# A change to a kernel

A Trainium2 kernel in Tile for eight cores. Each change is traced through the code before it is run; then its result is given, and at the end why.

## The inputs

From the reference program:

~~~python
kernel_name = 'mk_decoder_postln_d1_seqx_r4_f066ce'
~~~

The reference program's inputs, by name, type and shape, before any split over the cores:

~~~text
x: bfloat16 [8, 512, 256]
ctx_1024: bfloat16 [8, 512, 256]
L0_attn_Wq: bfloat16 [256, 256]
L0_attn_bq: bfloat16 [256]
L0_attn_Wk: bfloat16 [256, 256]
L0_attn_bk: bfloat16 [256]
L0_attn_Wv: bfloat16 [256, 256]
L0_attn_bv: bfloat16 [256]
L0_attn_Wp: bfloat16 [256, 256]
L0_attn_bp: bfloat16 [256]
L0_xattn_W_Q: bfloat16 [16, 256, 64]
L0_xattn_W_K: bfloat16 [16, 256, 64]
L0_xattn_W_V: bfloat16 [16, 256, 64]
L0_xattn_W_O: bfloat16 [16, 64, 256]
L0_xattn_b_Q: bfloat16 [16, 64]
L0_xattn_b_K: bfloat16 [16, 64]
L0_xattn_b_V: bfloat16 [16, 64]
L0_xattn_b_O: bfloat16 [256]
L0_ffn_Wg: bfloat16 [8, 256]
L0_ffn_W1: bfloat16 [8, 512, 256]
L0_ffn_b1: bfloat16 [8, 512]
L0_ffn_W2: bfloat16 [8, 512, 256]
L0_ffn_b2: bfloat16 [8, 512]
L0_ffn_W3: bfloat16 [8, 256, 512]
L0_ffn_b3: bfloat16 [8, 256]
~~~

## The kernel

This version passes the check below.

~~~python
import concourse.bass as bass
import concourse.tile as tile
from concourse import mybir
BF = mybir.dt.bfloat16
F32 = mybir.dt.float32
I32 = mybir.dt.int32
I16 = mybir.dt.int16
ALU = mybir.AluOpType
ACT = mybir.ActivationFunctionType
AX = mybir.AxisListType
ET = mybir.EngineType
ALL8 = ("core_a", "core_b", "hbm")
RG = [list(range(8))]
MAGIC = 1.5 * 2.0**20
def input_shard_spec():
    return {
        "x": (ALL8, None, None),
        "ctx_1024": (ALL8, None, None),
        "L0_xattn_W_Q": (ALL8, None, None),
        "L0_xattn_W_K": (ALL8, None, None),
        "L0_xattn_W_V": (ALL8, None, None),
        "L0_ffn_W1": (ALL8, None, None),
        "L0_ffn_W2": (ALL8, None, None),
        "L0_ffn_W3": (ALL8, None, None),
    }
def kernel(tc, ins, outs):
    nc = tc.nc
    with (
        tc.sbuf_pool(name="cst", bufs=1) as cst,
        tc.sbuf_pool(name="wk", bufs=2) as wk,
        tc.psum_pool(name="pp", bufs=2) as pp,
        tc.manual_schedule(engines={ET.PE, ET.Activation, ET.DVE, ET.Pool}),
    ):
        body(tc, nc, ins, outs[0], cst, wk, pp)
def body(tc, nc, ins, out, cst, wk, pp):
    V, S, G, T = nc.vector, nc.scalar, nc.gpsimd, nc.tensor
    def big(name, shape=(128, 2, 512)):
        return pp.tile(list(shape), F32, name=name, tag="big", bufs=2)
    def mm(name, shape=(128, 512), dt=F32):
        return pp.tile(list(shape), dt, name=name, tag="mm", bufs=2)
    def zb(name, shape=(128, 512), dt=F32):
        return pp.tile(list(shape), dt, name=name, tag="z", bufs=2)
    def tmpf(name, shape=(128, 512), dt=F32):
        return wk.tile(list(shape), dt, name=name, tag="tmpf", bufs=4)
    ident = cst.tile([128, 128], BF, name="ident")
    G.memset(ident[:], 0.0)
    G.affine_select(out=ident[:], in_=ident[:], compare_op=ALU.not_equal, fill=1.0, base=0,
                    pattern=[[-1, 128]], channel_multiplier=1)
    wqkv_sh = cst.tile([128, 3, 2, 2, 64], BF, name="wqkv_sh")
    x_nat = cst.tile([128, 4, 256], BF, name="x_nat")
    ctx_nat = cst.tile([128, 4, 256], BF, name="ctx_nat", tag="ctxy")
    wa = cst.tile([128, 2, 4, 256], BF, name="wa")
    w12n = cst.tile([128, 2, 4, 256], BF, name="w12n", tag="acc")
    w3n = cst.tile([128, 2, 512], BF, name="w3n")
    wo = cst.tile([128, 8, 256], BF, name="wo")
    bfree = cst.tile([1, 4, 256], BF, name="bfree")
    brow = cst.tile([82, 128], BF, name="brow")
    bkn = cst.tile([8, 128], BF, name="bkn")
    wgn = cst.tile([8, 256], BF, name="wgn")
    b3n = cst.tile([8, 256], BF, name="b3n")
    def ldw(q, i, n):
        q.dma_start(out=wqkv_sh[:, i], in_=ins[f"L0_xattn_W_{n}"].rearrange("h (ko p) d -> p h ko d", p=128))
    def lda(q, i, n):
        q.dma_start(out=wa[:, :, i, :], in_=ins[f"L0_attn_W{n}"].rearrange("(o p) d -> p o d", p=128))
    ldw(nc.sync, 0, "K")
    nc.scalar.dma_start(out=x_nat[:], in_=ins["x"][0].rearrange("(o p) d -> p o d", p=128))
    ldw(nc.sync, 1, "V")
    ldw(nc.scalar, 2, "Q")
    lda(nc.sync, 0, "k")
    lda(nc.scalar, 1, "v")
    nc.sync.dma_start(out=ctx_nat[:], in_=ins["ctx_1024"][0].rearrange("(o p) d -> p o d", p=128))
    S.preload_act_table_set("exp_and_others")
    lda(nc.sync, 2, "q")
    nc.sync.dma_start(out=bkn[:], in_=ins["L0_xattn_b_K"].rearrange("(j a) d -> j (a d)", a=2))
    lda(nc.sync, 3, "p")
    wz = cst.tile([128, 512], BF, name="wz")
    V.memset(wz[:], 0.0)
    ones = cst.tile([1, 128], BF, name="ones")
    V.memset(ones[:], 1.0)
    mhalf = cst.tile([128, 4], F32, name="mhalf")
    V.memset(mhalf[:], -0.5)
    def fill(ap, n):
        for i in range(n):
            T.matmul(ap, lhsT=wz[:, 0:128], rhs=wz[:], start=True, stop=True)
    def tpose(dst, blocks, cp, ps):
        for i, b in enumerate(blocks):
            T.transpose(ps[:, i, :], b, ident[:])
        cp(dst, ps[:, :len(blocks), :])
    def tp8(name, alloc):
        return alloc(name, (128, 8, 128), BF)
    vcopy = lambda o, i: V.tensor_copy(o, i)
    scopy = lambda o, i: S.copy(o, i)
    w8 = cst.tile([128, 3, 2, 2, 64], BF, name="w8")
    wall = cst.tile([128, 8, 768], BF, name="wall")
    c8 = cst.tile([128, 4, 256], BF, name="c8")
    bdmask = cst.tile([128, 128], F32, name="bdmask")
    kv_ps = []
    with tc.collective(replica_groups=RG, shared_outs=[wall[:]], sems=1, stream="a") as cc:
        G.dma_start(out=bfree[:, 0, :], in_=ins["L0_attn_bk"][:].unsqueeze(0))
        G.dma_start(out=bfree[:, 1, :], in_=ins["L0_attn_bv"][:].unsqueeze(0))
        G.dma_start(out=brow[80:82, :], in_=ins["L0_attn_bq"].rearrange("(o p) -> o p", p=128))
        G.dma_start(out=bfree[:, 2, :], in_=ins["L0_attn_bp"][:].unsqueeze(0))
        G.dma_start(out=brow[64:72, :], in_=ins["L0_xattn_b_Q"].rearrange("(j a) d -> j (a d)", a=2))
        G.dma_start(out=brow[72:80, :], in_=ins["L0_xattn_b_V"].rearrange("(j a) d -> j (a d)", a=2))
        G.dma_start(out=brow[0:32, :], in_=ins["L0_ffn_b1"].rearrange("e (o p) -> (e o) p", p=128))
        G.dma_start(out=brow[32:64, :], in_=ins["L0_ffn_b2"].rearrange("e (o p) -> (e o) p", p=128))
        G.memset(bdmask[:], 1.0)
        G.affine_select(out=bdmask[:], in_=bdmask[:], compare_op=ALU.is_ge, fill=0.0, base=0,
                        pattern=[[-16, 8], [0, 16]], channel_multiplier=1)
        G.affine_select(out=bdmask[:], in_=bdmask[:], compare_op=ALU.is_ge, fill=0.0, base=15,
                        pattern=[[16, 8], [0, 16]], channel_multiplier=-1)
        e8 = tmpf("r8e", (128, 3, 256), BF)
        t8 = wk.tile([128, 1024], F32, name="r8t", bufs=1)
        for w in range(3):
            src = wqkv_sh[:, w].rearrange("p h k d -> p (h k d)")
            t = t8[:, w * 256:(w + 1) * 256]
            V.tensor_scalar(e8[:, w].bitcast(I16), src.bitcast(I16), 0x7F80, None, op0=ALU.bitwise_and)
            V.tensor_scalar(e8[:, w], e8[:, w], 2.0**-6, MAGIC, op0=ALU.max, op1=ALU.mult)
            V.tensor_tensor(t, src, e8[:, w], op=ALU.add)
            V.tensor_tensor(w8[:, w].rearrange("p k h d -> p h k d"), t.rearrange("p (h k d) -> p h k d", h=2, k=2),
                            e8[:, w].rearrange("p (h k d) -> p h k d", h=2, k=2), op=ALU.subtract)
        inc = cc.remote_dma_broadcast_einops(wall[:], w8[:].rearrange("p w k h d -> p (w k h d)"), remote_sem=cc.sems[0], repeat="R p f -> S p R f")
        for tl in (w12n[:, 0, 0, 0:1], w12n[:, 1, 0, 0:1], w3n[:, 0, 0:1], wo[:, 0, 0:1]):
            G.memset(tl, 0.0)
        for i in range(2):
            nc.sync.dma_start(out=w12n[:, i], in_=ins[f"L0_ffn_W{i + 1}"][0].rearrange("(o p) h -> p o h", p=128))
        nc.sync.dma_start(out=w3n[:], in_=ins["L0_ffn_W3"][0].rearrange("(o p) f -> p o f", p=128))
        nc.sync.dma_start(out=wo[:], in_=ins["L0_xattn_W_O"].rearrange("h d m -> (h d) m").rearrange("(o p) m -> p o m", p=128))
        csrc = ctx_nat[:].rearrange("p a b -> p (a b)")
        ec = wk.tile([128, 1024], BF, name="r8c", bufs=1)
        V.tensor_scalar(ec[:].bitcast(I16), csrc.bitcast(I16), 0x7F80, None, op0=ALU.bitwise_and)
        V.tensor_scalar(ec[:], ec[:], 2.0**-6, MAGIC, op0=ALU.max, op1=ALU.mult)
        G.tensor_tensor(t8[:], csrc, ec[:], op=ALU.add)
        G.tensor_tensor(c8[:].rearrange("p a b -> p (a b)"), t8[:], ec[:], op=ALU.subtract)
        G.dma_start(out=wgn[:], in_=ins["L0_ffn_Wg"][:])
        G.dma_start(out=b3n[:], in_=ins["L0_ffn_b3"][:])
        G.dma_start(out=bfree[:, 3, :], in_=ins["L0_xattn_b_O"][:].unsqueeze(0))
        cc.wait_inc(cc.sems[0], inc, acquire=[wall[:]])
    wallv = wall[:].rearrange("p r (w k c) -> p r w k c", w=3, k=2)
    wt = cst.tile([128, 24, 128], BF, name="wt")
    wmoe = cst.tile([128, 8, 24, 128], BF, name="wmoe")
    xT = cst.tile([128, 2, 4, 128], BF, name="xT")
    pre = big("pre")
    kvps = [(zb("kps0", (128, 2, 256)), big("vps0", (128, 2, 256))), (zb("kps1", (128, 2, 256)), big("vps1", (128, 2, 256)))]
    fill(pre[:, 0, :], 6)
    for tg in range(2):
        tpose(xT[:, :, tg * 2:tg * 2 + 2, :], [x_nat[:, to, o * 128:(o + 1) * 128] for o in range(2) for to in (2 * tg, 2 * tg + 1)],
              lambda d, p: S.copy(d, p.rearrange("p (a b) c -> p a b c", a=2)), mm("xtp", (128, 4, 128), BF))
    xTv = xT[:].rearrange("p a b c -> p a (b c)")
    fill(pre[:, 0, :], 2)
    kvn = cst.tile([128, 4, 2, 256], BF, name="kvn")
    bcol = cst.tile([128, 82], F32, name="bcol")
    for tg in range(2):
        pk, pv_ = kvps[tg]
        for w, pb in ((0, pk), (1, pv_)):
            for i in range(2):
                to = tg * 2 + i
                for o in range(2):
                    T.matmul(pb[:, i, :], lhsT=xT[:, o, to, :], rhs=wa[:, o, w, :], start=(o == 0), stop=False)
                T.matmul(pb[:, i, :], lhsT=ones[:], rhs=bfree[:, w, :], start=False, stop=True)
        ek = tmpf("ek", (128, 2, 256))
        S.activation(ek[:], pk[:], ACT.Exp)
        rk = tmpf("rk", (128, 2, 256))
        S.activation(rk[:], pk[:], ACT.Relu)
        V.tensor_copy(kvn[:, tg * 2:tg * 2 + 2, 1, :], pv_[:])
        V.scalar_tensor_tensor(kvn[:, tg * 2:tg * 2 + 2, 0, :], in0=ek[:], scalar=1.0, in1=rk[:], op0=ALU.min, op1=ALU.add)
        if tg == 0:
            bps = zb("bps", (128, 82), BF)
            T.transpose(bps[:], brow[:], ident[:82, :82])
            V.tensor_copy(bcol[:], bps[:])
    bkc = cst.tile([128, 8], F32, name="bkc")
    qT1 = cst.tile([128, 2, 512], BF, name="qT1")
    qe = []
    for m in range(2):
        ps = mm("qps")
        for o in range(2):
            T.matmul(ps[:], lhsT=wa[:, o, 2, m * 128:(m + 1) * 128], rhs=xTv[:, o, :], start=(o == 0), stop=(o == 1))
        qe.append((tmpf("eq"), tmpf("rq"), ps))
    V.tensor_scalar(qe[1][1][:], qe[1][2][:], bcol[:, 81:82], 0.0, op0=ALU.add, op1=ALU.max)
    S.activation(qe[0][0][:], qe[0][2][:], ACT.Exp, bias=bcol[:, 80:81])
    S.activation(qe[0][1][:], qe[0][2][:], ACT.Relu, bias=bcol[:, 80:81])
    S.activation(qe[1][0][:], qe[1][2][:], ACT.Exp, bias=bcol[:, 81:82])
    pre = big("pre")
    fill(pre[:, 0, :], 2)
    kvbd = cst.tile([128, 2, 128], BF, name="kvbd")
    bkp = mm("bkp", (128, 8), BF)
    T.transpose(bkp[:], bkn[:], ident[:8, :8])
    S.copy(bkc[:], bkp[:])
    for m in range(2):
        ps = big("bdps", (128, 128))
        for to in range(4):
            T.matmul(ps[:], lhsT=kvn[:, to, 0, m * 128:(m + 1) * 128], rhs=kvn[:, to, 1, m * 128:(m + 1) * 128], start=(to == 0), stop=(to == 3))
        V.tensor_tensor(kvbd[:, m, :], ps[:], bdmask[:], op=ALU.mult)
    for m in range(2):
        V.scalar_tensor_tensor(qT1[:, m, :], in0=qe[m][0][:], scalar=1.0, in1=qe[m][1][:], op0=ALU.min, op1=ALU.add)
    x1 = cst.tile([128, 4, 256], F32, name="x1")
    x8 = cst.tile([128, 4, 256], BF, name="x8")
    x8T = [cst.tile([128, 2, 2, 128], BF, name=f"x8T{h}") for h in range(2)]
    a1s = []
    oT1 = cst.tile([128, 2, 2, 256], BF, name="oT1")
    for h in range(2):
        ps = zb("a1ps", (128, 2, 256))
        a1s.append(ps)
        T.matmul(ps[:], lhsT=ones[:], rhs=bfree[:, 2:3, :].to_broadcast([1, 2, 256]), start=True, stop=False)
        for i in range(2):
            T.matmul(ps[:, i, :], lhsT=ident[:], rhs=x_nat[:, h * 2 + i, :], start=False, stop=False)
    c8T = cst.tile([128, 2, 512], BF, name="c8T")
    kT = cst.tile([128, 8, 512], BF, name="kT", tag="every0")
    vv = cst.tile([128, 4, 16, 65], BF, name="vv", tag="every1")
    G.memset(vv[:, :, :, 64:65], 1.0)
    def kproj(j):
        ps = mm("kps")
        for o in range(2):
            T.matmul(ps[:], lhsT=wallv[:, j, 0, o, :], rhs=c8T[:, o, :], start=(o == 0), stop=(o == 1))
        S.activation(kT[:, j, :], ps[:], ACT.Identity, bias=bkc[:, j:j + 1])
    def vproj(to, g, cp):
        ps = mm("vps")
        for o in range(2):
            T.matmul(ps[:], lhsT=c8T[:, o, to * 128:(to + 1) * 128], rhs=wallv[:, 4 * g:4 * g + 4, 1, o, :], start=(o == 0), stop=(o == 1))
        cp(vv[:, to, 8 * g:8 * g + 8, 0:64], ps[:].rearrange("p (b c) -> p b c", c=64))
    def ln_stats(srcs):
        n = len(srcs)
        mv = wk.tile([128, n, 2], F32, name="lnmv", bufs=3)
        for i, s in enumerate(srcs):
            st = wk.tile([128, 6], F32, name="lnst", bufs=4)
            V.bn_stats(out=st[:], in_=s)
            V.bn_aggr(out=mv[:, i, :], in_=st[:])
        rs = wk.tile([128, n], F32, name="lnrs", bufs=3)
        V.tensor_scalar(rs[:], mv[:, :, 1], 1e-5, None, op0=ALU.add)
        G.tensor_tensor(rs[:], rs[:], mhalf[:, :n], op=ALU.pow)
        return mv, rs
    def ln_apply(dst, s, st, i):
        V.tensor_scalar(dst, s, st[0][:, i, 0:1], st[1][:, i:i + 1], op0=ALU.subtract, op1=ALU.mult)
    def ln1a(h):
        return ln_stats([a1s[h][:, i, :] for i in range(2)])
    def ln1b(h, st, pool):
        sl = slice(h * 2, h * 2 + 2)
        e = tmpf("x8e", (128, 2, 256))
        t = tmpf("x8t", (128, 2, 256))
        for i in range(2):
            ln_apply(x1[:, h * 2 + i, :], a1s[h][:, i, :], st, i)
            yield
        V.tensor_scalar(e[:].bitcast(I32), x1[:, sl, :].bitcast(I32), 0x7F800000, None, op0=ALU.bitwise_and)
        yield
        V.tensor_scalar(e[:], e[:], 2.0**-6, MAGIC, op0=ALU.max, op1=ALU.mult)
        yield
        for E, i in ((V, 0), (G if pool else V, 1)):
            E.tensor_tensor(t[:, i], x1[:, h * 2 + i, :], e[:, i], op=ALU.add)
            E.tensor_tensor(x8[:, h * 2 + i, :], t[:, i], e[:, i], op=ALU.subtract)
            yield
    def x8tr(h):
        tpose(x8T[h][:].rearrange("p a b c -> p (a b) c"), [x8[:, h * 2 + i, o * 128:(o + 1) * 128] for o in range(2) for i in range(2)],
              vcopy, mm("x8p", (128, 4, 128), BF))
    def wtr(i, cp):
        if i < 2:
            blocks = [w12n[:, i, fo, ho * 128:(ho + 1) * 128] for ho in range(2) for fo in range(4)]
        else:
            blocks = [w3n[:, ho, fo * 128:(fo + 1) * 128] for fo in range(4) for ho in range(2)]
        tpose(wt[:, i * 8:i * 8 + 8, :], blocks, cp, tp8("wtp", mm))
    for h in range(2):
        po = [mm("o1ps", (128, 256)) for m in range(2)]
        for m in range(2):
            T.matmul(po[m][:], lhsT=kvbd[:, m, :], rhs=qT1[:, m, h * 256:(h + 1) * 256], start=True, stop=True)
        V.tensor_copy(oT1[:, h, 0, :], po[0][:])
        S.copy(oT1[:, h, 1, :], po[1][:])
        if h == 0:
            ps = tp8("ctp", mm)
            for i, (o, to) in enumerate((o, to) for o in range(2) for to in range(4)):
                T.transpose(ps[:, i, :], c8[:, to, o * 128:(o + 1) * 128], ident[:])
            S.copy(c8T[:].rearrange("p a (b c) -> p (a b) c", c=128), ps[:])
        for i in range(2):
            for m in range(2):
                T.matmul(a1s[h][:, i, :], lhsT=oT1[:, h, m, i * 128:(i + 1) * 128], rhs=wa[:, m, 3, :], start=False, stop=(m == 1 and i == 1))
    st0 = ln1a(0)
    st1 = ln1a(1)
    kproj(0)
    kproj(1)
    with tc.collective(replica_groups=RG, shared_outs=[wmoe[:]], sems=1, stream="b") as cc:
        for _ in ln1b(0, st0, True):
            pass
        for i in range(3):
            wtr(i, scopy)
        vproj(0, 0, scopy)
        x8tr(0)
        inc = cc.remote_dma_broadcast_einops(wmoe[:].rearrange("p r a b -> p r (a b)"), wt[:].rearrange("p a b -> p (a b)"),
                                             remote_sem=cc.sems[0], repeat="R p f -> S p R f")
        cc.wait_inc(cc.sems[0], inc, acquire=[wmoe[:]])
    qT = [cst.tile([128, 8, 256], BF, name=f"qT{h}") for h in range(2)]
    zT = [cst.tile([128, 8, 2, 128], BF, name=f"zT{h}") for h in range(2)]
    pTs = {}
    OFF = {0: 0, 1: 256, 2: 512, 3: 768}
    def qproj(h, j, onact=False):
        ps = mm("qxps", (128, 256))
        for o in range(2):
            T.matmul(ps[:], lhsT=wallv[:, j, 2, o, :], rhs=x8T[h][:, o], start=(o == 0), stop=(o == 1))
        if onact:
            S.activation(qT[h][:, j, :], ps[:], ACT.Identity, bias=bcol[:, 64 + j:65 + j])
        else:
            V.tensor_scalar(qT[h][:, j, :], ps[:], bcol[:, 64 + j:65 + j], None, op0=ALU.add)
    def score(h, j, g):
        if g == h * 0:
            pTs[h, j] = wk.tile([128, 2, 384 + 512 * h], BF, name="pT", tag=f"pT{h}", bufs=4 - h)
        pT = pTs[h, j]
        diag = g == h
        n = 384 if diag else 512
        lo = g * 512
        ps = big("sps")
        for b in range(2):
            kt = g * 2 + b
            q0 = 128 if diag and b else 0
            for hh in range(2):
                T.matmul(ps[:, hh, b * 256:b * 256 + 256 - q0], lhsT=kT[64 * hh:64 * hh + 64, j, kt * 128:kt * 128 + 128],
                         rhs=qT[h][64 * hh:64 * hh + 64, j, q0:256], start=True, stop=True)
        S.activation(pT[:, :, lo:lo + n], ps[:, :, :n], ACT.Exp, scale=0.125)
        if diag:
            blk = pT[:, :, lo:lo + n].rearrange("p h (b c) -> p h b c", c=128)[:, :, 0::2, :]
            G.affine_select(out=blk, in_=blk, compare_op=ALU.is_ge, fill=0.0, base=0, pattern=[[0, 2], [0, 2], [1, 128]], channel_multiplier=-1)
    zn = [cst.tile([128, 2, 1024], BF, name=f"zn{h}") for h in range(2)]
    rall = [cst.tile([128, 8, 4, 1], F32, name=f"rall{h}") for h in range(2)]
    def pv(h, j):
        pT = pTs[h, j]
        zps = zb("zps", (128, 2, 2, 65))
        for qt in range(2):
            for hh in range(2):
                for kt in range(2 * h + qt + 1):
                    o = OFF[kt] + (qt * 128 if kt != 2 * h + 1 else 0)
                    T.matmul(zps[:, qt, hh, :], lhsT=pT[:, hh, o:o + 128], rhs=vv[:, kt, 2 * j + hh, :],
                             start=(kt == 0), stop=(kt == 2 * h + qt))
        zf = zps[:].rearrange("p a b c -> p (a b) c")
        V.reciprocal(rall[h][:, j], zf[:, :, 64:65])
        V.tensor_tensor(zn[h][:, :, j * 128:(j + 1) * 128].rearrange("p a (b c) -> p a b c", c=64), zps[:, :, :, 0:64],
                        rall[h][:, j].rearrange("p (a b) c -> p a b c", a=2).to_broadcast([128, 2, 2, 64]), op=ALU.mult)
    def ztr(h, jp):
        ps = zb("ztp", (128, 2, 2, 128), BF)
        for p in range(2):
            j = 2 * jp + p
            for qt in range(2):
                T.transpose(ps[:, p, qt, :], zn[h][:, qt, j * 128:(j + 1) * 128], ident[:])
        for p in range(2):
            j = 2 * jp + p
            V.tensor_scalar(zT[h][:, j], ps[:, p], bcol[:, 72 + j:73 + j], None, op0=ALU.add)
    x2b = cst.tile([128, 4, 256], BF, name="x2b")
    x2T = [cst.tile([128, 2, 2, 128], BF, name=f"x2T{h}") for h in range(2)]
    acc = cst.tile([128, 4, 256], F32, name="acc", tag="acc")
    comb = cst.tile([128, 4, 8], F32, name="comb")
    lst = [cst.tile([1, 10], I32, name=f"lst{h}") for h in range(2)]
    use = [cst.tile([1, 8], I32, name=f"use{h}") for h in range(2)]
    dsc = cst.tile([1, 8], F32, name="dsc")
    G.iota(dsc[:], pattern=[[1, 8]], base=2**23, channel_multiplier=0, allow_small_or_imprecise_dtypes=True)
    n16 = cst.tile([128, 1], BF, name="n16")
    G.memset(n16[:], 16.0)
    wgT = cst.tile([128, 2, 8], BF, name="wgT")
    def consts():
        gps = mm("gps", (128, 2, 8), BF)
        for o in range(2):
            T.transpose(gps[:, o, :], wgn[:, o * 128:(o + 1) * 128], ident[:8, :8])
        V.tensor_copy(wgT[:], gps[:])
    def post(h):
        sl = slice(h * 2, h * 2 + 2)
        pb = mm("ops", (128, 2, 256))
        r = tmpf("res1", (128, 2, 256))
        for i in range(2):
            for j in range(8):
                T.matmul(pb[:, i, :], lhsT=zT[h][:, j, i, :], rhs=wo[:, j, :], start=(j == 0), stop=False)
                if j == 3 or (j == 7 and i == 0):
                    if j == 7:
                        T.matmul(pb[:, i, :], lhsT=ones[:], rhs=bfree[:, 3, :], start=False, stop=True)
                    yield
        T.matmul(pb[:, 1, :], lhsT=ones[:], rhs=bfree[:, 3, :], start=False, stop=True)
        V.tensor_tensor(r[:], pb[:], x1[:, sl, :], op=ALU.add)
        st = ln_stats([r[:, i, :] for i in range(2)])
        yield
        for i in range(2):
            ln_apply(x2b[:, h * 2 + i, :], r[:, i, :], st, i)
        yield
        tpose(x2T[h][:].rearrange("p a b c -> p (a b) c"), [x2b[:, h * 2 + i, o * 128:(o + 1) * 128] for o in range(2) for i in range(2)],
              scopy, mm("x2p", (128, 4, 128), BF))
        yield
        ps = mm("gps2", (128, 2, 8))
        for i in range(2):
            for o in range(2):
                T.matmul(ps[:, i, :], lhsT=x2T[h][:, o, i, :], rhs=wgT[:, o, :], start=(o == 0), stop=(o == 1))
        lg = wk.tile([128, 2, 8], F32, name="lg", bufs=1)
        V.tensor_copy(lg[:], ps[:])
        m8 = wk.tile([128, 2, 8], F32, name="m8", bufs=1)
        for i in range(2):
            V.max(out=m8[:, i, :], in_=lg[:, i, :])
        ge = wk.tile([128, 2, 8], F32, name="ge", bufs=1)
        V.tensor_tensor(ge[:], lg[:], m8[:, :, 1:2].to_broadcast([128, 2, 8]), op=ALU.is_ge)
        act = wk.tile([128, 8], BF, name="act", bufs=1)
        V.tensor_tensor(act[:], ge[:, 0, :], ge[:, 1, :], op=ALU.max)
        yield
        cnt = mm("cnt", (1, 8))
        T.matmul(cnt[:], lhsT=n16[:], rhs=act[:], start=True, stop=True)
        key = wk.tile([1, 8], F32, name="key", bufs=1)
        k8 = wk.tile([1, 8], F32, name="k8", bufs=1)
        V.scalar_tensor_tensor(key[:], in0=cnt[:], scalar=16.0, in1=dsc[:], op0=ALU.min, op1=ALU.add)
        V.max(out=k8[:], in_=key[:])
        V.tensor_scalar(lst[h][:, 0:8], k8[:].bitcast(I32), 7, None, op0=ALU.bitwise_and)
        V.tensor_scalar(use[h][:], k8[:].bitcast(I32), 16, None, op0=ALU.bitwise_and)
        yield
        md = wk.tile([128, 2, 1], F32, name="md", bufs=1)
        V.tensor_tensor(md[:], m8[:, :, 0:1], m8[:, :, 1:2], op=ALU.add)
        d8 = wk.tile([128, 2, 8], F32, name="d8", bufs=1)
        V.scalar_tensor_tensor(d8[:], in0=md[:].to_broadcast([128, 2, 8]), scalar=-0.5, in1=lg[:], op0=ALU.mult, op1=ALU.add)
        S.activation(d8[:], d8[:], ACT.Tanh)
        V.tensor_scalar(d8[:], d8[:], 0.5, 0.5, op0=ALU.mult, op1=ALU.add)
        V.tensor_tensor(comb[:, sl, :], d8[:], ge[:], op=ALU.mult)
        cb = wk.tile([128, 2, 8], BF, name="cb", bufs=1)
        V.tensor_copy(cb[:], comb[:, sl, :])
        yield
        cps2 = mm("cps2", (8, 2, 128), BF)
        for i in range(2):
            T.transpose(cps2[:, i, :], cb[:, i, :], ident[:])
        cT = wk.tile([8, 2, 128], BF, name="cT", bufs=1)
        V.tensor_copy(cT[:], cps2[:])
        yield
        bp3 = mm("bps3", (128, 2, 256))
        for i in range(2):
            T.matmul(bp3[:, i, :], lhsT=cT[:, i, :], rhs=b3n[:], start=True, stop=True)
        for i in range(2):
            V.scalar_tensor_tensor(acc[:, h * 2 + i, :], in0=r[:, i, :], scalar=st[1][:, i:i + 1], in1=bp3[:, i, :], op0=ALU.mult, op1=ALU.add)
        yield
        nact = wk.tile([1, 2], F32, name="nact", bufs=1)
        wgt = wk.tile([1, 9], F32, name="wgt", bufs=1)
        cum = wk.tile([1, 8], F32, name="cum", bufs=1)
        num = wk.tile([1, 8], F32, name="num", bufs=1)
        G.memset(wgt[:, 8:9], 0.0)
        G.tensor_copy(wgt[:, 0:8], use[h][:])
        G.tensor_copy(cum[:], use[h][:])
        G.tensor_copy(num[:], lst[h][:, 0:8])
        G.memset(wgt[:, 0:3], 16.0)
        G.tensor_tensor(wgt[:, 0:8], wgt[:, 0:8], wgt[:, 1:9], op=ALU.subtract)
        G.tensor_tensor(num[:], wgt[:, 0:8], num[:], op=ALU.mult)
        G.tensor_tensor(cum[:, 0:4], cum[:, 0:4], cum[:, 4:8], op=ALU.add)
        G.tensor_tensor(cum[:, 0:2], cum[:, 0:2], cum[:, 2:4], op=ALU.add)
        G.tensor_tensor(nact[:, 0:1], cum[:, 0:1], cum[:, 1:2], op=ALU.add)
        G.tensor_tensor(num[:, 0:4], num[:, 0:4], num[:, 4:8], op=ALU.add)
        G.tensor_tensor(num[:, 0:2], num[:, 0:2], num[:, 2:4], op=ALU.add)
        G.tensor_tensor(nact[:, 1:2], num[:, 0:1], num[:, 1:2], op=ALU.add)
        G.tensor_scalar(lst[h][:, 8:10], nact[:], 1 / 16, None, op0=ALU.mult)
        yield
    def step(g):
        next(g, None)
    l1 = ln1b(1, st1, True)
    kproj(2)
    qproj(0, 0)
    qproj(0, 1, True)
    vproj(1, 0, scopy)
    score(0, 0, 0)
    step(l1)
    step(l1)
    qproj(0, 2)
    score(0, 1, 0)
    kproj(3)
    K = lambda j: (lambda: kproj(j))
    VP = lambda t, g: (lambda: vproj(t, g, scopy))
    units = [[K(4)], [K(5)], [VP(0, 1)], [VP(1, 1), K(6)], [K(7)], [VP(2, 0)], [VP(3, 0)], [VP(2, 1), VP(3, 1)]]
    for j in range(8):
        for u in units[j]:
            u()
        if j + 2 < 8:
            score(0, j + 2, 0)
        if j + 3 < 8:
            qproj(0, j + 3)
        pv(0, j)
        if j < 4:
            step(l1)
        if j == 5:
            consts()
        if j == 6:
            x8tr(1)
        if j % 2 == 0 and j:
            ztr(0, j // 2 - 1)
    for j in range(2):
        qproj(1, j)
    score(1, 0, 0)
    ztr(0, 3)
    score(1, 0, 1)
    pa = post(0)
    slots = {(0, 1): 1, (1, 0): 1, (1, 1): 1, (2, 0): 1, (3, 0): 1, (4, 0): 1, (5, 0): 1, (5, 1): 1, (6, 0): 1, (7, 1): 1}
    for j in range(8):
        if j + 1 < 8:
            score(1, j + 1, 0)
        if j + 2 < 8:
            qproj(1, j + 2)
        for _ in range(slots.get((j, 0), 0)):
            step(pa)
        if j + 1 < 8:
            score(1, j + 1, 1)
        if j:
            pv(1, j - 1)
        if j > 2 and j % 2:
            ztr(1, (j - 3) // 2)
        for _ in range(slots.get((j, 1), 0)):
            step(pa)
    dm = wk.tile([128, 1], F32, name="dm", bufs=1)
    S.activation(dm[:], pTs[1, 7][:, 0, 0:1], ACT.Silu)
    ENG = [ET.PE, ET.Activation, ET.DVE]
    WHY = "the count less one and the expert numbers are 0 to 7 by their making"
    def load(ap, mx, engines=None):
        _, vals = nc.values_load_multi_w_load_instructions(ap, engines=engines or ENG, min_val=0, max_val=mx, skip_runtime_bounds_check_because=WHY)
        return vals
    b1v = bcol[:, 0:32].rearrange("p (e f) -> p e f", f=4)
    b2v = bcol[:, 32:64].rearrange("p (e f) -> p e f", f=4)
    hT = [cst.tile([128, 256], BF, name=f"hT{i}") for i in range(4)]
    def up(h, e, fo, hook=None):
        gvp = (mm if fo % 2 else big)("gvp", (128, 2, 256))
        for w in range(2):
            for o in range(2):
                T.matmul(gvp[:, w, :], lhsT=wmoe[:, bass.ds(e, 1), w * 8 + o * 4 + fo, :].rearrange('p a b -> p (a b)'), rhs=x2T[h][:, o], start=(o == 0), stop=(o == 1))
        if hook is not None:
            hook()
        s = wk.tile([128, 256], BF, name="sil", bufs=3)
        S.activation(s[:], gvp[:, 0, :], ACT.Silu, bias=b1v[:, bass.ds(e, 1), fo])
        if fo == 1:
            v = wk.tile([128, 256], BF, name="vlin", bufs=2)
            S.activation(v[:], gvp[:, 1, :], ACT.Identity, bias=b2v[:, bass.ds(e, 1), fo])
            G.tensor_tensor(hT[fo][:], v[:], s[:], op=ALU.mult)
        else:
            V.scalar_tensor_tensor(hT[fo][:], in0=gvp[:, 1, :], scalar=b2v[:, bass.ds(e, 1), fo], in1=s[:], op0=ALU.add, op1=ALU.mult)
    def down(e, eo, fo, i, s=None):
        T.matmul(eo[:, i if s is None else s, :], lhsT=hT[fo][:, i * 128:(i + 1) * 128], rhs=wmoe[:, bass.ds(e, 1), 16 + fo * 2:18 + fo * 2, :].rearrange('p e a b -> p (e a b)'), start=(fo == 0 and (s is not None or i == 0)), stop=(fo == 3 and (s is not None or i == 1)))
    def combine(h, e, eo, i, s=None):
        to = h * 2 + i
        V.scalar_tensor_tensor(acc[:, to, :], in0=eo[:, i if s is None else s, :], scalar=comb[:, to, bass.ds(e, 1)], in1=acc[:, to, :], op0=ALU.mult, op1=ALU.add)
    def stage(cur, prev, hooks={}):
        if prev is not None:
            eo = zb("eo", (128, 2, 256))
        for fo in range(4):
            if prev is not None:
                for i in range(2):
                    down(prev[1], eo, fo, i)
                if fo == 3:
                    for i in range(2):
                        combine(prev[0], prev[1], eo, i)
            if cur is not None:
                up(cur[0], cur[1], fo, hooks.get(fo))
    def last(h, e):
        eo = [zb("eo", (128, 1, 256)) for i in range(2)]
        for i in range(2):
            for fo in range(4):
                down(e, eo[i], fo, i, 0)
            combine(h, e, eo[i], i, 0)
    def uses(h):
        return load(use[h][0:1, 3:5], 16, mybir.ALL_ENGINES)
    def rest_of(h, u, e2, e3):
        with tc.If(u[0] > 0):
            stage((h, e3), (h, e2))
            with tc.If(u[1] > 0):
                (n,) = load(lst[h][0:1, 8:9], 8, mybir.ALL_ENGINES)
                with tc.For_i(4, n, iteration_sync="reg_based") as k:
                    e = load(lst[h][0:1, bass.ds(k - 1, 2)], 7)
                    stage((h, e[1]), (h, e[0]))
    y = cst.tile([128, 4, 256], BF, name="y", tag="ctxy")
    every = [cst.tile([128, 8, 512], BF, name=f"every{h}", tag=f"every{h}") for h in range(2)]
    def fin(h, cc):
        st = ln_stats([acc[:, h * 2 + i, :] for i in range(2)])
        yield
        for i in range(2):
            ln_apply(y[:, h * 2 + i, :], acc[:, h * 2 + i, :], st, i)
        yield cc.remote_dma_broadcast_einops(every[h][:], y[:, h * 2:h * 2 + 2, :].rearrange("p a b -> p (a b)"), remote_sem=cc.sems[0], repeat="R p f -> S p R f")
    def store(h):
        for i in range(2):
            t0 = h * 256 + i * 128
            nc.sync.dma_start(out=out[:, t0:t0 + 128, :].rearrange("r p d -> p r d"), in_=every[h][:, :, i * 256:(i + 1) * 256])
    va = load(lst[0][0:1, 0:4], 7)
    pc = post(1)
    st_ = lambda: step(pc)
    sa = lambda: step(pa)
    st2 = lambda: (st_(), st_())
    stage((0, va[0]), None, {0: lambda: pv(1, 7), 1: lambda: (ztr(1, 3), step(pa)), 2: st2, 3: st2})
    with tc.collective(replica_groups=RG, shared_outs=[every[0][:]], sems=1, stream="a") as cc:
        stage((0, va[1]), (0, va[0]), {0: lambda: [None for _ in pa], 3: st_})
        ua = uses(0)
        stage((0, va[2]), (0, va[1]), {0: st_, 1: st_, 3: st_})
        (ea,) = load(lst[0][0:1, 9:10], 7)
        rest_of(0, ua, va[2], va[3])
        vb = load(lst[1][0:1, 0:4], 7)
        fa = fin(0, cc)
        stage((1, vb[0]), (0, ea), {0: st_, 1: st_, 2: st_, 3: st_})
        incs = []
        stage((1, vb[1]), (1, vb[0]), {0: lambda: step(fa), 3: lambda: incs.append(next(fa))})
        ub = uses(1)
        cc.wait_inc(cc.sems[0], incs[0], acquire=[every[0][:]])
    with tc.collective(replica_groups=RG, shared_outs=[every[1][:]], sems=1, stream="b") as cc:
        store(0)
        stage((1, vb[2]), (1, vb[1]))
        (eb,) = load(lst[1][0:1, 9:10], 7)
        rest_of(1, ub, vb[2], vb[3])
        last(1, eb)
        fb = fin(1, cc)
        step(fb)
        inc = next(fb)
        cc.wait_inc(cc.sems[0], inc, acquire=[every[1][:]])
    store(1)
~~~

## The check

Each version is built for the chip and then run in the instruction-level simulator with its race detector on. The run must end, and the outputs must be finite and agree with the reference within bounds. A version can fail by a data race, a semaphore race, a deadlock, NaN or inf, wrong values, a read of memory that it has not written, or a refusal by the build. The simulator fills memory that was never written with NaN and refuses most reads of bytes that still belong to an earlier tile. Tile gives a tile its slot at its first write; tiles of one tag take their slots in the order in which the code first writes them, while other ready work may be reordered; a deadlock over slots is found when the kernel is built. The race detector takes semaphore waits and drains, with what follows from them, as order. Queue order serves between TensorE's matmuls and transposes, except in the row-tile case below; on another engine it does not order a compute instruction's write after an earlier compute instruction's read, whatever the distance. It also counts as data races, when nothing orders them, two engines on one PSUM bank and 32-partition quadrant, reads included; two matmuls from different row tiles of one tiling mode into one bank and quadrant; and two Pool instructions in which different Q7 cores both read or both write the same 16 partitions, the cores being counted from each operand's start partition. A wait on an engine's compute instruction covers its earlier compute instructions. Most reads of SBUF or PSUM bytes last written under another tensor's name are refused, padding included.

## Change 1, to the kernel above

~~~diff
--- before.py
+++ after.py
@@ -47,9 +47,9 @@
     G.affine_select(out=ident[:], in_=ident[:], compare_op=ALU.not_equal, fill=1.0, base=0,
                     pattern=[[-1, 128]], channel_multiplier=1)
     wqkv_sh = cst.tile([128, 3, 2, 2, 64], BF, name="wqkv_sh")
-    x_nat = cst.tile([128, 4, 256], BF, name="x_nat")
+    x_nat = cst.tile([128, 4, 256], BF, name="x_nat", tag="x_nat")
     ctx_nat = cst.tile([128, 4, 256], BF, name="ctx_nat", tag="ctxy")
-    wa = cst.tile([128, 2, 4, 256], BF, name="wa")
+    wa = cst.tile([128, 2, 4, 256], BF, name="wa", tag="wa")
     w12n = cst.tile([128, 2, 4, 256], BF, name="w12n", tag="acc")
     w3n = cst.tile([128, 2, 512], BF, name="w3n")
     wo = cst.tile([128, 8, 256], BF, name="wo")
@@ -91,7 +91,7 @@
     vcopy = lambda o, i: V.tensor_copy(o, i)
     scopy = lambda o, i: S.copy(o, i)
     w8 = cst.tile([128, 3, 2, 2, 64], BF, name="w8")
-    wall = cst.tile([128, 8, 768], BF, name="wall")
+    wall = cst.tile([128, 8, 768], BF, name="wall", tag="wall")
     c8 = cst.tile([128, 4, 256], BF, name="c8")
     bdmask = cst.tile([128, 128], F32, name="bdmask")
     kv_ps = []
@@ -139,7 +139,7 @@
     wallv = wall[:].rearrange("p r (w k c) -> p r w k c", w=3, k=2)
     wt = cst.tile([128, 24, 128], BF, name="wt")
     wmoe = cst.tile([128, 8, 24, 128], BF, name="wmoe")
-    xT = cst.tile([128, 2, 4, 128], BF, name="xT")
+    xT = cst.tile([128, 2, 4, 128], BF, name="xT", tag="xT")
     pre = big("pre")
     kvps = [(zb("kps0", (128, 2, 256)), big("vps0", (128, 2, 256))), (zb("kps1", (128, 2, 256)), big("vps1", (128, 2, 256)))]
     fill(pre[:, 0, :], 6)
@@ -148,7 +148,7 @@
               lambda d, p: S.copy(d, p.rearrange("p (a b) c -> p a b c", a=2)), mm("xtp", (128, 4, 128), BF))
     xTv = xT[:].rearrange("p a b c -> p a (b c)")
     fill(pre[:, 0, :], 2)
-    kvn = cst.tile([128, 4, 2, 256], BF, name="kvn")
+    kvn = cst.tile([128, 4, 2, 256], BF, name="kvn", tag="kvn")
     bcol = cst.tile([128, 82], F32, name="bcol")
     for tg in range(2):
         pk, pv_ = kvps[tg]
@@ -205,8 +205,8 @@
         for i in range(2):
             T.matmul(ps[:, i, :], lhsT=ident[:], rhs=x_nat[:, h * 2 + i, :], start=False, stop=False)
     c8T = cst.tile([128, 2, 512], BF, name="c8T")
-    kT = cst.tile([128, 8, 512], BF, name="kT", tag="every0")
-    vv = cst.tile([128, 4, 16, 65], BF, name="vv", tag="every1")
+    kT = cst.tile([128, 8, 512], BF, name="kT")
+    vv = cst.tile([128, 4, 16, 65], BF, name="vv")
     G.memset(vv[:, :, :, 64:65], 1.0)
     def kproj(j):
         ps = mm("kps")
@@ -218,14 +218,15 @@
         for o in range(2):
             T.matmul(ps[:], lhsT=c8T[:, o, to * 128:(to + 1) * 128], rhs=wallv[:, 4 * g:4 * g + 4, 1, o, :], start=(o == 0), stop=(o == 1))
         cp(vv[:, to, 8 * g:8 * g + 8, 0:64], ps[:].rearrange("p (b c) -> p b c", c=64))
-    def ln_stats(srcs):
+    def ln_stats(srcs, mv=None, rs=None):
         n = len(srcs)
-        mv = wk.tile([128, n, 2], F32, name="lnmv", bufs=3)
+        if mv is None:
+            mv = wk.tile([128, n, 2], F32, name="lnmv", bufs=3)
+            rs = wk.tile([128, n], F32, name="lnrs", bufs=3)
         for i, s in enumerate(srcs):
             st = wk.tile([128, 6], F32, name="lnst", bufs=4)
             V.bn_stats(out=st[:], in_=s)
             V.bn_aggr(out=mv[:, i, :], in_=st[:])
-        rs = wk.tile([128, n], F32, name="lnrs", bufs=3)
         V.tensor_scalar(rs[:], mv[:, :, 1], 1e-5, None, op0=ALU.add)
         G.tensor_tensor(rs[:], rs[:], mhalf[:, :n], op=ALU.pow)
         return mv, rs
@@ -286,7 +287,7 @@
                                              remote_sem=cc.sems[0], repeat="R p f -> S p R f")
         cc.wait_inc(cc.sems[0], inc, acquire=[wmoe[:]])
     qT = [cst.tile([128, 8, 256], BF, name=f"qT{h}") for h in range(2)]
-    zT = [cst.tile([128, 8, 2, 128], BF, name=f"zT{h}") for h in range(2)]
+    zT = [cst.tile([128, 8, 2, 128], BF, name=f"zT{h}", tag=("kvn", "zT1")[h]) for h in range(2)]
     pTs = {}
     OFF = {0: 0, 1: 256, 2: 512, 3: 768}
     def qproj(h, j, onact=False):
@@ -315,7 +316,7 @@
         if diag:
             blk = pT[:, :, lo:lo + n].rearrange("p h (b c) -> p h b c", c=128)[:, :, 0::2, :]
             G.affine_select(out=blk, in_=blk, compare_op=ALU.is_ge, fill=0.0, base=0, pattern=[[0, 2], [0, 2], [1, 128]], channel_multiplier=-1)
-    zn = [cst.tile([128, 2, 1024], BF, name=f"zn{h}") for h in range(2)]
+    zn = [cst.tile([128, 2, 1024], BF, name=f"zn{h}", tag=("wa", "zn1")[h]) for h in range(2)]
     rall = [cst.tile([128, 8, 4, 1], F32, name=f"rall{h}") for h in range(2)]
     def pv(h, j):
         pT = pTs[h, j]
@@ -344,7 +345,7 @@
     acc = cst.tile([128, 4, 256], F32, name="acc", tag="acc")
     comb = cst.tile([128, 4, 8], F32, name="comb")
     lst = [cst.tile([1, 10], I32, name=f"lst{h}") for h in range(2)]
-    use = [cst.tile([1, 8], I32, name=f"use{h}") for h in range(2)]
+    use = [cst.tile([1, 9], I32, name=f"use{h}") for h in range(2)]
     dsc = cst.tile([1, 8], F32, name="dsc")
     G.iota(dsc[:], pattern=[[1, 8]], base=2**23, channel_multiplier=0, allow_small_or_imprecise_dtypes=True)
     n16 = cst.tile([128, 1], BF, name="n16")
@@ -355,10 +356,62 @@
         for o in range(2):
             T.transpose(gps[:, o, :], wgn[:, o * 128:(o + 1) * 128], ident[:8, :8])
         V.tensor_copy(wgT[:], gps[:])
+    def keep(name, shape, dt=F32):
+        return [cst.tile(shape, dt, name=f"{name}{h}") for h in range(2)]
+    res = [cst.tile([128, 2, 256], F32, name=f"res{h}", tag=("xT", "x_nat")[h]) for h in range(2)]
+    res_mv, res_rs = keep("rmv", [128, 2, 2]), keep("rrs", [128, 2])
+    lgs, m8s, ges, d8s = (keep(n, [128, 2, 8]) for n in ("lg", "m8", "ge", "d8"))
+    acts, cbs, cTs = keep("act", [128, 9], BF), keep("cb", [128, 2, 8], BF), keep("cT", [8, 2, 128], BF)
+    def guard(h):
+        mx = wk.tile([128, 2], F32, name="gmx", bufs=1)
+        bits = rall[h][:].rearrange("p a b c -> p (a b c)").bitcast(I32)
+        V.tensor_reduce(out=mx[:, 0:1], in_=bits, op=ALU.max, axis=AX.X)
+        V.tensor_reduce(out=mx[:, 1:2], in_=bits, op=ALU.min, axis=AX.X)
+        V.tensor_scalar(mx[:, 0:1], mx[:, 0:1], float(0x69045951), None, op0=ALU.is_ge)
+        V.scalar_tensor_tensor(acts[h][:, 8:9], in0=mx[:, 1:2], scalar=float(0x0DA24260), in1=mx[:, 0:1], op0=ALU.is_lt, op1=ALU.max)
+    def safe(h):
+        with tc.For_i(0, 8) as j:
+            for qt in range(2):
+                q0 = h * 256 + qt * 128
+                zr = zb("zr", (128, 2, 64))
+                zs = wk.tile([128, 2, 64], BF, name="zs", bufs=1)
+                for hh in range(2):
+                    P = slice(64 * hh, 64 * hh + 64)
+                    ps = mm("srow")
+                    qz = wk.tile([128, 128], BF, name="qz", bufs=1)
+                    V.memset(qz[:], 0.0)
+                    V.tensor_copy(qz[P, :], qT[h][P, bass.ds(j, 1), qt * 128:qt * 128 + 128].rearrange("p a b -> p (a b)"))
+                    T.matmul(ps[:], lhsT=qz[:], rhs=kT[:, bass.ds(j, 1), :].rearrange("p a b -> p (a b)"), start=True, stop=True)
+                    sc = tmpf("sc")
+                    V.tensor_scalar(sc[:], ps[:], 0.125, None, op0=ALU.mult)
+                    G.affine_select(out=sc[:], in_=sc[:], compare_op=ALU.is_ge, fill=-1000.0, base=q0, pattern=[[-1, 512]], channel_multiplier=1)
+                    nm = wk.tile([128, 2], F32, name="nm", bufs=1)
+                    V.tensor_reduce(out=nm[:, 0:1], in_=sc[:], op=ALU.max, axis=AX.X)
+                    V.tensor_scalar(nm[:, 0:1], nm[:, 0:1], -1.0, None, op0=ALU.mult)
+                    S.activation(sc[:], sc[:], ACT.Exp, bias=nm[:, 0:1], accum_out=nm[:, 1:2])
+                    V.reciprocal(nm[:, 1:2], nm[:, 1:2])
+                    pn = wk.tile([128, 512], BF, name="pn", bufs=1)
+                    V.tensor_scalar(pn[:], sc[:], nm[:, 1:2], None, op0=ALU.mult)
+                    pt = mm("ptp", (128, 4, 128), BF)
+                    for kt in range(4):
+                        T.transpose(pt[:, kt, :], pn[:, kt * 128:(kt + 1) * 128], ident[:])
+                    ptn = wk.tile([128, 4, 128], BF, name="ptn", bufs=1)
+                    V.tensor_copy(ptn[:], pt[:])
+                    for kt in range(4):
+                        T.matmul(zr[:, hh, :], lhsT=ptn[:, kt, :], rhs=vv[:, kt, bass.ds(j * 2 + hh, 1), 0:64].rearrange("p a b -> p (a b)"), start=(kt == 0), stop=(kt == 3))
+                V.tensor_copy(zs[:], zr[:])
+                zt = mm("ztr", (128, 128), BF)
+                T.transpose(zt[:], zs[:].rearrange("p a b -> p (a b)"), ident[:])
+                V.tensor_scalar(zT[h][:, bass.ds(j, 1), qt, :].rearrange("p a b -> p (a b)"), zt[:], bv8[:, bass.ds(j, 1)], None, op0=ALU.add)
+        with tc.For_i(0, 1):
+            g = post(h)
+            for _ in range(10):
+                next(g)
+            S.activation(dm[:], lgs[h][:, 0, 0:1], ACT.Silu)
     def post(h):
         sl = slice(h * 2, h * 2 + 2)
         pb = mm("ops", (128, 2, 256))
-        r = tmpf("res1", (128, 2, 256))
+        r, lg, m8, ge, d8, act, cb, cT = (t[h] for t in (res, lgs, m8s, ges, d8s, acts, cbs, cTs))
         for i in range(2):
             for j in range(8):
                 T.matmul(pb[:, i, :], lhsT=zT[h][:, j, i, :], rhs=wo[:, j, :], start=(j == 0), stop=False)
@@ -368,7 +421,7 @@
                     yield
         T.matmul(pb[:, 1, :], lhsT=ones[:], rhs=bfree[:, 3, :], start=False, stop=True)
         V.tensor_tensor(r[:], pb[:], x1[:, sl, :], op=ALU.add)
-        st = ln_stats([r[:, i, :] for i in range(2)])
+        st = ln_stats([r[:, i, :] for i in range(2)], res_mv[h], res_rs[h])
         yield
         for i in range(2):
             ln_apply(x2b[:, h * 2 + i, :], r[:, i, :], st, i)
@@ -380,39 +433,33 @@
         for i in range(2):
             for o in range(2):
                 T.matmul(ps[:, i, :], lhsT=x2T[h][:, o, i, :], rhs=wgT[:, o, :], start=(o == 0), stop=(o == 1))
-        lg = wk.tile([128, 2, 8], F32, name="lg", bufs=1)
         V.tensor_copy(lg[:], ps[:])
-        m8 = wk.tile([128, 2, 8], F32, name="m8", bufs=1)
         for i in range(2):
             V.max(out=m8[:, i, :], in_=lg[:, i, :])
-        ge = wk.tile([128, 2, 8], F32, name="ge", bufs=1)
         V.tensor_tensor(ge[:], lg[:], m8[:, :, 1:2].to_broadcast([128, 2, 8]), op=ALU.is_ge)
-        act = wk.tile([128, 8], BF, name="act", bufs=1)
-        V.tensor_tensor(act[:], ge[:, 0, :], ge[:, 1, :], op=ALU.max)
-        yield
-        cnt = mm("cnt", (1, 8))
+        V.tensor_tensor(act[:, 0:8], ge[:, 0, :], ge[:, 1, :], op=ALU.max)
+        yield
+        cnt = mm("cnt", (1, 9))
         T.matmul(cnt[:], lhsT=n16[:], rhs=act[:], start=True, stop=True)
         key = wk.tile([1, 8], F32, name="key", bufs=1)
         k8 = wk.tile([1, 8], F32, name="k8", bufs=1)
-        V.scalar_tensor_tensor(key[:], in0=cnt[:], scalar=16.0, in1=dsc[:], op0=ALU.min, op1=ALU.add)
+        V.scalar_tensor_tensor(key[:], in0=cnt[:, 0:8], scalar=16.0, in1=dsc[:], op0=ALU.min, op1=ALU.add)
         V.max(out=k8[:], in_=key[:])
         V.tensor_scalar(lst[h][:, 0:8], k8[:].bitcast(I32), 7, None, op0=ALU.bitwise_and)
-        V.tensor_scalar(use[h][:], k8[:].bitcast(I32), 16, None, op0=ALU.bitwise_and)
+        V.tensor_scalar(use[h][:, 0:8], k8[:].bitcast(I32), 16, None, op0=ALU.bitwise_and)
+        V.tensor_scalar(use[h][:, 8:9], cnt[:, 8:9], 1.0, 16.0, op0=ALU.add, op1=ALU.min)
         yield
         md = wk.tile([128, 2, 1], F32, name="md", bufs=1)
         V.tensor_tensor(md[:], m8[:, :, 0:1], m8[:, :, 1:2], op=ALU.add)
-        d8 = wk.tile([128, 2, 8], F32, name="d8", bufs=1)
         V.scalar_tensor_tensor(d8[:], in0=md[:].to_broadcast([128, 2, 8]), scalar=-0.5, in1=lg[:], op0=ALU.mult, op1=ALU.add)
         S.activation(d8[:], d8[:], ACT.Tanh)
         V.tensor_scalar(d8[:], d8[:], 0.5, 0.5, op0=ALU.mult, op1=ALU.add)
         V.tensor_tensor(comb[:, sl, :], d8[:], ge[:], op=ALU.mult)
-        cb = wk.tile([128, 2, 8], BF, name="cb", bufs=1)
         V.tensor_copy(cb[:], comb[:, sl, :])
         yield
         cps2 = mm("cps2", (8, 2, 128), BF)
         for i in range(2):
             T.transpose(cps2[:, i, :], cb[:, i, :], ident[:])
-        cT = wk.tile([8, 2, 128], BF, name="cT", bufs=1)
         V.tensor_copy(cT[:], cps2[:])
         yield
         bp3 = mm("bps3", (128, 2, 256))
@@ -426,8 +473,8 @@
         cum = wk.tile([1, 8], F32, name="cum", bufs=1)
         num = wk.tile([1, 8], F32, name="num", bufs=1)
         G.memset(wgt[:, 8:9], 0.0)
-        G.tensor_copy(wgt[:, 0:8], use[h][:])
-        G.tensor_copy(cum[:], use[h][:])
+        G.tensor_copy(wgt[:, 0:8], use[h][:, 0:8])
+        G.tensor_copy(cum[:], use[h][:, 0:8])
         G.tensor_copy(num[:], lst[h][:, 0:8])
         G.memset(wgt[:, 0:3], 16.0)
         G.tensor_tensor(wgt[:, 0:8], wgt[:, 0:8], wgt[:, 1:9], op=ALU.subtract)
@@ -494,7 +541,10 @@
             ztr(1, (j - 3) // 2)
         for _ in range(slots.get((j, 1), 0)):
             step(pa)
-    dm = wk.tile([128, 1], F32, name="dm", bufs=1)
+        if j == 2:
+            guard(0)
+    dm = cst.tile([128, 1], F32, name="dm")
+    bv8 = bcol[:, 72:80]
     S.activation(dm[:], pTs[1, 7][:, 0, 0:1], ACT.Silu)
     ENG = [ET.PE, ET.Activation, ET.DVE]
     WHY = "the count less one and the expert numbers are 0 to 7 by their making"
@@ -543,7 +593,7 @@
                 down(e, eo[i], fo, i, 0)
             combine(h, e, eo[i], i, 0)
     def uses(h):
-        return load(use[h][0:1, 3:5], 16, mybir.ALL_ENGINES)
+        return load(use[h][0:1, 3:9], 16, mybir.ALL_ENGINES)
     def rest_of(h, u, e2, e3):
         with tc.If(u[0] > 0):
             stage((h, e3), (h, e2))
@@ -553,7 +603,7 @@
                     e = load(lst[h][0:1, bass.ds(k - 1, 2)], 7)
                     stage((h, e[1]), (h, e[0]))
     y = cst.tile([128, 4, 256], BF, name="y", tag="ctxy")
-    every = [cst.tile([128, 8, 512], BF, name=f"every{h}", tag=f"every{h}") for h in range(2)]
+    every = [cst.tile([128, 8, 512], BF, name=f"every{h}", tag=("wall", "every1")[h]) for h in range(2)]
     def fin(h, cc):
         st = ln_stats([acc[:, h * 2 + i, :] for i in range(2)])
         yield
@@ -564,6 +614,9 @@
         for i in range(2):
             t0 = h * 256 + i * 128
             nc.sync.dma_start(out=out[:, t0:t0 + 128, :].rearrange("r p d -> p r d"), in_=every[h][:, :, i * 256:(i + 1) * 256])
+    ua = uses(0)
+    with tc.If(ua[5] > 0):
+        safe(0)
     va = load(lst[0][0:1, 0:4], 7)
     pc = post(1)
     st_ = lambda: step(pc)
@@ -571,17 +624,18 @@
     st2 = lambda: (st_(), st_())
     stage((0, va[0]), None, {0: lambda: pv(1, 7), 1: lambda: (ztr(1, 3), step(pa)), 2: st2, 3: st2})
     with tc.collective(replica_groups=RG, shared_outs=[every[0][:]], sems=1, stream="a") as cc:
-        stage((0, va[1]), (0, va[0]), {0: lambda: [None for _ in pa], 3: st_})
-        ua = uses(0)
+        stage((0, va[1]), (0, va[0]), {0: lambda: (guard(1), [None for _ in pa]), 3: st_})
         stage((0, va[2]), (0, va[1]), {0: st_, 1: st_, 3: st_})
         (ea,) = load(lst[0][0:1, 9:10], 7)
         rest_of(0, ua, va[2], va[3])
+        ub = uses(1)
+        with tc.If(ub[5] > 0):
+            safe(1)
         vb = load(lst[1][0:1, 0:4], 7)
         fa = fin(0, cc)
         stage((1, vb[0]), (0, ea), {0: st_, 1: st_, 2: st_, 3: st_})
         incs = []
         stage((1, vb[1]), (1, vb[0]), {0: lambda: step(fa), 3: lambda: incs.append(next(fa))})
-        ub = uses(1)
         cc.wait_inc(cc.sems[0], incs[0], acquire=[every[0][:]])
     with tc.collective(replica_groups=RG, shared_outs=[every[1][:]], sems=1, stream="b") as cc:
         store(0)
~~~

### Trace

1. Hunks in order.
 - Tags are given to `x_nat`, `wa`, `wall`, `xT` and `kvn`; `kT` and `vv` leave tags `every0`/`every1`.
 - `ln_stats` can take fixed `mv`, `rs`.
 - `zT0` joins tag `kvn`, `zn0` joins `wa`. `use` grows to nine ints.
 - New: `res` (tags `xT`, `x_nat`), the `keep` tiles, `guard`, `safe`. `post` uses the kept tiles, and `cnt` becomes (1, 9).
 - `guard(0)` runs at j == 2. `dm` moves to `cst`, and `bv8` is new.
 - `uses` loads six values. `every0` joins tag `wall`.
 - `ua`, `If`, `safe(0)` come before `va`; `guard(1)` is in a hook; `ub`, `If`, `safe(1)` come before `vb`.

2. Shared slots, sizes. `xT` is 2·4·128·2 = 2048 B and `res0` 2·256·4 = 2048. `x_nat` is 2048, equal to `res1`. `kvn` and `zT0` are both 4096, as are `wa` and `zn0`. `wall` is 12288 and `every0` 8192.
 Last uses of the old tiles: `xT` in the `qps` matmuls; `x_nat` in the `a1ps` matmuls; `kvn` in `bdps`; `wa` in `rhs=wa[:, m, 3, :]`. The new tiles are first written by `post`, `ztr` and `pv`, all later in code. No slot waits on a later reader.

3. Is `wall` still read when remote cores write `every0`? Its last reader is `qproj(1, 7)`, issued at j = 5 of the second attention loop, before the collective whose `shared_outs` names `every[0]`. `safe` does not touch `wall`, and stream "a"'s first broadcast was closed by `cc.wait_inc`. `safe(1)` reads `kT` and `vv` while `every[0]` is exposed, but both now have their own slots. Closed.

4. Space. `vv` and `every1` no longer share, about +8.2 KiB; `zT0` and `zn0` give back 8 KiB. The new tiles (`qz` 256, `zs` 256, `pn` 1024, `ptn` 1024, kept tiles) add about 4 KiB. The growth is small.

5. Is `guard` fed? It reads all of `rall[h]`. `pv(0, 0..7)` all precede `guard(0)`. `pv(1, 7)` is in hook 0 of the first `stage`, and `guard(1)` in hook 0 of the second. The bitcast int32 values are reduced by max and min along the free axis into fp32; no sum is formed. It writes `acts[h][:, 8:9]`.
 The reader is the `cnt` matmul, in the eighth `step` of `post`. For `pa` the slots give 1 at (0,1), 2 at (1,0), 3 at (1,1), 4 at (2,0), 5 at (3,0), 6 at (4,0), 7 at (5,0), 8 at (5,1); the guard at j = 2 is earlier. `pc` has made 4 steps when `guard(1)` runs. All nine columns are written before the read.

6. What does the flag do? `V.tensor_scalar(use[h][:, 8:9], cnt[:, 8:9], 1.0, 16.0, op0=ALU.add, op1=ALU.min)`. With no flagged partition `cnt` is 0 and the value is min(0+1, 16) = 1. With one flagged it is min(17, 16) = 16. `ua[5]` is entry 3+5 = 8 and the test is `> 0`, so `safe` always runs, on every core. Values 1 and 16 stay inside `max_val=16`. The fallback must therefore be right in full.

7. `safe`, trip j = 0, qt = 0, hh = 0. `qz` is zeroed and partitions 0..63 filled from `qT`. The K=128 matmul with `kT[:, j, :]` gives q·k for that head alone, since the other 64 rows are zero and `kT` is fully written. The output is 512 fp32, one bank. For hh = 1 the copy uses 64..127 in both operands, the same quadrants.
 The mask keeps q0 + p − k ≥ 0 with q0 = 256h + 128qt, which is causal; at h = 1, qt = 1, q0 = 384. Pool touches only `sc` in SBUF, legal since the Trainium skill's PSUM page bars GpSimd from PSUM.

8. Softmax. `nm[:, 0:1]` is the negated row max; `Exp` with that bias puts the row sum in `nm[:, 1:2]`, whose write precedes the reciprocal. Masked entries are exp(−1000 − max), zero for ordinary scores. Every row's maximum gives exp(0) = 1, so the sum is at least 1 and no infinity arises.
 `pn` is transposed in four blocks into a BF16 PSUM tile of 1 KiB, copied to `ptn`, and multiplied by `vv[:, kt, j*2+hh, 0:64]`. Masked key blocks contribute zero, and `vv` is finite for all four `kt`.

9. Does the second head's `start` damage the first in `zr`? The group at hh = 0 ends with kt == 3 before hh = 1 begins. The skill's PSUM page says `first_mm` clears bits over the bank and leaves the data, so the finished half stays. `zs` is copied once both are done. The transpose gives [(hh d), q], and `bv8[:, j]` is `bcol` 72+j, the same layout and bias as `ztr`. The last trip, j = 7, indexes `vv` at 15 of 16 and `zT` at 7 of 8.

10. PSUM slots within a trip: `srow`, `ptp`, `ztr` use tag `mm` with 2 buffers, each drained by one VectorE read before the next need; `zr` uses tag `z`. No earlier tile is held across the `If`: `pa` has stopped after its tenth yield with `cps2` already copied to `cT`, and `pc` has stopped after its eighth with `cnt` consumed. `pTs[1, 7]` stays live for `pv(1, 7)`, but its tag is not used in `safe`. No wait cycle appears.

11. Do two `post` generators agree? Inside `safe`, ten `next` calls end after `cT`; `post` has twelve yields, so none raises. They rewrite `res`, `res_mv`, `res_rs`, `x2b`, `x2T`, `lst[0:8]`, `use`, `comb`, `cT`. The outer `pa` continues at step 11, reading `r`, `st` and `cT`, all persistent tiles now rewritten, and writes `acc` once. For h = 1, `pc` has made 4 + 1 + 3 = 8 steps; its step 9 recomputes `d8` and `comb` from the new `lg`, `m8`, `ge`. A stale rotating tile was the suspicion; `r, lg, m8, ge, d8, act, cb, cT = (t[h] ...)` closes it.

12. Order of loads. `va` and `vb` are loaded after their `safe`, so they see the rewritten lists. `lst[h][8:10]` is written by step 12 and read later as `ea`, `eb` and `n`. `ua[0]`, `ua[1]` were loaded before the rewrite: could the active count differ? For ordinary scores the two softmax forms differ only in rounding, so a change needs a near tie in the gate. A possible risk, not a certain one.

13. Control flow. `uses` loads on `mybir.ALL_ENGINES`, so the `If` and its loops have their registers on Pool and all others. `tc.For_i(0, 8)` uses the default barrier. All eight cores take the branch, and no broadcast of the open collective has been issued inside it. `dm` and `bv8` are bound before `safe` is called. How many registers six values need cannot be formed from the printed lines.

14. Weighing. The always-true flag costs time but selects a path that computes the same attention. The riskiest new access is `every[0]` in the old `wall` bytes, closed by the last `qproj(1, 7)` before that collective. The remaining risks are gate ties against the early `ua` and the builder's handling of loops inside an `If` inside a collective. A pass is forecast.

Verdict before the run: it passes the check (chance of passing: 77 in 100).

### Result

The version passed the check.

## Why change 1 passed

A near version deadlocked:

~~~text
concourse.bass_interp.DeadlockException: Deadlock detected!
Tile zT1_428 (needed by I-920, InstTensorScalarPtr from kernel.py::342) is waiting for a slot of tag 'qT1' of pool 'cst' (bufs=1); all of that tag's slots are held by qT1_426.
If the tiles on a line above must be live at the same time, raise bufs= for their tag or give some of them another tag.
Core 0, ins I-921, InstTensorScalarPtr from kernel.py::342 deadlocked waiting for instruction I-920, InstTensorScalarPtr from kernel.py::342 to start in instruction I-921
Core 0, ins I-932, InstTensorScalarPtr from kernel.py::300 deadlocked waiting for instruction I-921, InstTensorScalarPtr from kernel.py::342 to start in instruction I-932
[cut]
~~~

From that version to this one:

~~~diff
--- before.py
+++ after.py
@@ -170,5 +170,5 @@
             V.tensor_copy(bcol[:], bps[:])
     bkc = cst.tile([128, 8], F32, name="bkc")
-    qT1 = cst.tile([128, 2, 512], BF, name="qT1", tag="qT1")
+    qT1 = cst.tile([128, 2, 512], BF, name="qT1")
     qe = []
     for m in range(2):
@@ -288,5 +288,5 @@
         cc.wait_inc(cc.sems[0], inc, acquire=[wmoe[:]])
     qT = [cst.tile([128, 8, 256], BF, name=f"qT{h}") for h in range(2)]
-    zT = [cst.tile([128, 8, 2, 128], BF, name=f"zT{h}", tag=("kvn", "qT1")[h]) for h in range(2)]
+    zT = [cst.tile([128, 8, 2, 128], BF, name=f"zT{h}", tag=("kvn", "zT1")[h]) for h in range(2)]
     pTs = {}
     OFF = {0: 0, 1: 256, 2: 512, 3: 768}
@@ -448,5 +448,5 @@
         V.tensor_scalar(lst[h][:, 0:8], k8[:].bitcast(I32), 7, None, op0=ALU.bitwise_and)
         V.tensor_scalar(use[h][:, 0:8], k8[:].bitcast(I32), 16, None, op0=ALU.bitwise_and)
-        V.tensor_scalar(use[h][:, 8:9], cnt[:, 8:9], 0.0, 16.0, op0=ALU.add, op1=ALU.min)
+        V.tensor_scalar(use[h][:, 8:9], cnt[:, 8:9], 1.0, 16.0, op0=ALU.add, op1=ALU.min)
         yield
         md = wk.tile([128, 2, 1], F32, name="md", bufs=1)
~~~

The trace names `every[0]` over `wall` as the riskiest access, but the near run broke at another place: the slot of `zT[1]`. The pass rests on `tag=("kvn", "zT1")[h]`.

The near version gave `zT[1]` the tag `qT1`. That tag was meant to reuse the early `qT1` tile, whose last read is the `o1ps` matmul. But `qT[1]` is also named by `name=f"qT{h}"`, so it too is called `qT1`, and the message counts it under tag `qT1`. The numbers in `qT1_426` and `zT1_428` are two apart, as the code makes `qT0`, `qT1`, `zT0` and `zT1` in a row, while many tiles lie between the early `qT1` and `zT[1]`; so the holder is `qT[1]`.

`ztr(1, 0)` first writes `zT[1]` at j = 3, when `qproj` has filled head pairs 0 to 5. I-920 and I-921 are `ztr` writes; I-932, at line 300, is a VectorE write of `qproj`, by the code's order that of `qproj(1, 6)`, queued behind them. `score(1, 5..7)` and `safe(1)` read `qT[1]` later still, so its slot cannot be freed first: a cycle.

The deciding rule comes from the message: with `bufs=1` a tile waits until the tag's holder is released. In the passing version `zT[1]` has a tag of its own. `qT[1]` following the early `qT1` is harmless, because that tile's last read precedes `qproj(1, 0)`. The 0.0 to 1.0 edit, which forces `safe`, plays no part in the deadlock.

On a chip. No chip run of this version is shown, and a pass in the simulator leaves that open.

The trace in hindsight. The forecast was right, but the steps that carried it (3, 6 to 11) never tested the risk that the near run exposes. Step 2, on shared slots, compares only the five pairs it lists. It passes over `zT[1]`, and nothing later sees that the early `qT1` and `qT[1]` bear one name.

Step 4 is false at "about +8.2 KiB". The old `every1` slot was max(8192, 8320) = 8320 B. Split, the two take 8320 + 8192, so the growth is 8192 B, or 8 KiB, exactly what `zT0` and `zn0` give back (4096 + 4096).

The other counts hold: 8 steps of `pc`, 10 of `pa`, twelve yields, flag values 1 and 16. The pass settles step 12's gate-tie doubt for the tested inputs, and the doubts of steps 13 and 14 about registers and loops inside an `If`.

To carry over. When a tile is moved onto another tile's tag with `bufs=1`, list every tile under that tag, including those whose formatted names produce it, and check that the last access of each one first written earlier comes before the newcomer's first write on the in-order engines, and the newcomer's last access before the first write of each one that follows it.
